# A change to a kernel

A Trainium2 kernel in raw Bass. Each change is traced through the code before it is run; then its result is given, and at the end why.

## The inputs

The reference program's inputs, by name, type and shape:

~~~text
dense_ctx: float32 [2048, 16]
ids: int32 [2048, 39]
tbl_0: float32 [1000, 16]
tbl_1: float32 [1000, 16]
tbl_2: float32 [125000, 16]
tbl_3: float32 [12500, 16]
tbl_4: float32 [1250, 16]
tbl_5: float32 [125000, 16]
tbl_6: float32 [12500, 16]
tbl_7: float32 [1250, 16]
tbl_8: float32 [1000, 16]
tbl_9: float32 [1250, 16]
tbl_10: float32 [1000, 16]
tbl_11: float32 [125000, 16]
tbl_12: float32 [1000, 16]
tbl_13: float32 [1250, 16]
tbl_14: float32 [125000, 16]
tbl_15: float32 [125000, 16]
tbl_16: float32 [125000, 16]
tbl_17: float32 [125000, 16]
tbl_18: float32 [1250, 16]
tbl_19: float32 [12500, 16]
tbl_20: float32 [1250, 16]
tbl_21: float32 [1000, 16]
tbl_22: float32 [125000, 16]
tbl_23: float32 [1000, 16]
tbl_24: float32 [1000, 16]
tbl_25: float32 [1250, 16]
tbl_26: float32 [1250, 16]
tbl_27: float32 [1000, 16]
tbl_28: float32 [125000, 16]
tbl_29: float32 [125000, 16]
tbl_30: float32 [1250, 16]
tbl_31: float32 [1000, 16]
tbl_32: float32 [1250, 16]
tbl_33: float32 [125000, 16]
tbl_34: float32 [12500, 16]
tbl_35: float32 [12500, 16]
tbl_36: float32 [125000, 16]
tbl_37: float32 [1000, 16]
tbl_38: float32 [125000, 16]
W_top1: float32 [208, 512]
b_top1: float32 [512]
W_top2: float32 [512, 256]
b_top2: float32 [256]
W_top3: float32 [256, 1]
L0_rec_W0: float32 [1521, 128]
L0_rec_W1: float32 [2496, 128]
~~~

## The kernel

This version passes the check below. Lines that stand in the diff are not repeated here, as marked.

~~~python
import concourse.bass as bass
from concourse import mybir
from contextlib import ExitStack
BATCH, FIELDS, DIM, CH, HALF = 2048, 39, 16, 128, 64
PART = 128
BLOCKS = BATCH // PART
BLOCK_COLS = PART * DIM
STEPS = 2 * BLOCKS
COLS = BLOCK_COLS // 2
DIMS = DIM // 2
BANK = 512
XROWS = 2 * FIELDS
X_BLOCK = XROWS * BLOCK_COLS
SHIFTS = [[34, 14, 30], [8, 5, 1], [15, 28, 30], [11, 0, 9], [33, 2, 24]]
# ... lines 15 to 60 stand in the diff
            out.append([c])
    return out
TCH = 5
TLAST = FIELDS * DIM - 4 * PART
H1, H2, CTX = 512, 256, 16
M1, M2 = H1 // PART, H2 // PART
KB = HALF + CTX
def cin_kernel(nc, ids, tables, ctx_t, w0a, w0b, w1, w1s, b1, b2, wt1a, wt1b, wt2, wt3, ident, out):
    fp32, fp32r, u32 = mybir.dt.float32, mybir.dt.float32r, mybir.dt.uint32
    ALU, ACT, AX = mybir.AluOpType, mybir.ActivationFunctionType, mybir.AxisListType
    with ExitStack() as ctx:
        def sb(name, shape, dt=fp32):
            return ctx.enter_context(nc.sbuf_tensor(name, shape, dt))
        def ps(name, shape):
            return ctx.enter_context(nc.psum_tensor(name, shape, fp32))
        def sem(name):
            return ctx.enter_context(nc.semaphore(name))
        x_dram = nc.dram_tensor("x_dram", [BLOCKS * XROWS * BLOCK_COLS], fp32, kind="Internal").ap()
        h_dram = nc.dram_tensor("h_dram", [2, HALF, COLS], fp32, kind="Internal").ap()
        ids_now = sb("ids_now", [PART, FIELDS], u32)
        emb = sb("emb", [PART, FIELDS * DIM])
        emb_t = sb("emb_t", [PART, TCH * PART])
        ident_sb = sb("ident_sb", [PART, PART])
        shift_x = sb("shift_x", [PART, len(SHIFTS), COLS])
        tile_x = sb("tile_x", [PART, 2, XT, COLS])
        tile_h = sb("tile_h", [PART, 2, HT, COLS])
        prod = sb("prod", [PART, RING, COLS])
        high = sb("high", [PART, HIGHS, COLS], fp32r)
        low = sb("low", [PART, LOWS, COLS], fp32r)
        cur0 = sb("cur0", [PART, 2, COLS])
# ... lines 91 to 100 stand in the diff
        wt1b_sb = sb("wt1b_sb", [KB, H1])
        wt2_sb = sb("wt2_sb", [PART, M1, H2])
        wt3_sb = sb("wt3_sb", [PART, M2])
        b1_sb = sb("b1_sb", [PART, M1])
        b2_sb = sb("b2_sb", [PART, M2])
        hid1 = sb("hid1", [PART, M1, PART])
# ... lines 107 to 130 stand in the diff
        high_made = sem("high_made")
        low_made = sem("low_made")
        w1_in = sem("w1_in")
        context_in = sem("context_in")
        weights_high = sem("weights_high")
        weights_low = sem("weights_low")
        cur0_ready = sem("cur0_ready")
        cur1_ready = sem("cur1_ready")
        feat_b_ready = sem("feat_b_ready")
        feat_a_ready = sem("feat_a_ready")
        m1_done = sem("m1_done")
        m2_done = sem("m2_done")
        m3_done = sem("m3_done")
        hid1_ready = sem("hid1_ready")
        hid2_ready = sem("hid2_ready")
# ... lines 146 to 174 stand in the diff
                    base = x_at + copy * FIELDS * BLOCK_COLS
                    full = bass.AP(x_dram.tensor, base, [[PART, PART], [PART * PART, 4], [1, PART]])
                    rest = bass.AP(x_dram.tensor, base + 4 * PART * PART, [[PART, TLAST], [1, PART]])
# ... lines 178 to 183 stand in the diff
                sp.dma_start(feat_b[HALF:, :], ctx_t[:, bass.ds(at, PART)]).then_inc(context_in, 16)
# ... lines 185 to 190 stand in the diff
            sp.dma_start(w1s_sb, w1s).then_inc(w1_in, 16)
            sp.dma_start(w1_sb[:, :, :], w1).then_inc(weights_in, 16)
            sp.dma_start(wt1a_sb[:, :], wt1a).then_inc(weights_in, 16)
            sp.dma_start(wt1b_sb[:, :], wt1b).then_inc(weights_in, 16)
            sp.dma_start(wt2_sb[:, :, :], wt2).then_inc(weights_in, 16)
# ... lines 196 to 228 stand in the diff
                load_context(context_at, b)
            body(0, True, True)
            with sp.Fori(1, BLOCKS - 2) as b:
                body(b, True, True)
            body(BLOCKS - 2, False, True)
# ... lines 234 to 255 stand in the diff
                act.wait_ge(used, l0_end)
                if not first:
                    act.wait_ge(feat_b_ready, b)
                    act.wait_ge(h_stored[p], 16 * b)
                nc.scalar.activation(cur0[:, p, :], acc0[:, :], ACT.Relu).then_inc(cur0_ready, 1)
            def relu1(b, p, l1_end, first=False):
                act.wait_ge(used, l1_end)
# ... lines 263 to 272 stand in the diff
            def hidden1(b):
                act.wait_ge(m1_done, b + 1)
                for m in range(M1):
                    last = nc.scalar.activation(hid1[:, m, :], ps_m1[:, m, :], ACT.Relu,
                                                bias=b1_sb[:, m:m + 1])
                last.then_inc(hid1_ready, 1)
            def hidden2(b):
                act.wait_ge(m2_done, b + 1)
                for m in range(M2):
                    last = nc.scalar.activation(hid2[:, m, :], ps_m2[:, m * PART:(m + 1) * PART],
                                                ACT.Relu, bias=b2_sb[:, m:m + 1])
                last.then_inc(hid2_ready, 1)
            def score(b):
                act.wait_ge(m3_done, b + 1)
                if not (isinstance(b, int) and b == 0):
                    act.wait_ge(y_stored, 16 * b)
                nc.scalar.activation(y_now[:, :], ps_m2[0:1, 3 * PART:],
# ... lines 290 to 299 stand in the diff
                    if 0 < away < RING:
                        act.wait_ge(used, n + c + 1 - away)
# ... lines 302 to 333 stand in the diff
            body(0, True, True, False, True)
            body(1, True, True, True)
            with act.Fori(2, BLOCKS - 2) as b:
                body(b, True, True, True)
            body(BLOCKS - 2, False, True, True)
            body(BLOCKS - 1, False, False, True)
            hidden1(BLOCKS - 1)
            hidden2(BLOCKS - 1)
            score(BLOCKS - 1)
            act.wait_ge(y_stored, 16 * BLOCKS)
        @block.vector
        def _(dve):
            def multiply(n, slot, group, a, b, rows):
                many = len(group)
                if not (isinstance(n, int) and n + many <= RING):
                    dve.wait_ge(used, n + many - RING)
                nc.vector.tensor_tensor(prod[0:rows, slot:slot + many, :], a, b,
                                        ALU.mult).then_inc(made, many)
            def subtract(phase, b, i, c, newest, rows):
                n, k, slot, part = begins(phase, b)
                dve.wait_ge(high_made, k + i + 1)
                away = distance(phase, b, i, LOWS)
                if away and c - away > newest - RING:
                    dve.wait_ge(used, n + c + 1 - away)
                nc.vector.tensor_tensor(low[0:rows, (part + i) % LOWS, :],
# ... lines 359 to 368 stand in the diff
                        i, c = waiting.pop(0)
                        subtract(phase, b, i, c, made_here - 1, rows)
# ... lines 371 to 388 stand in the diff
            def sum_direct(b):
                dve.wait_ge(cur0_ready, 2 * b + 2)
                if not (isinstance(b, int) and b == 0):
                    dve.wait_ge(m1_done, b)
                sum_dims(cur0[0:HALF], feat_b[0:HALF, :], feat_b_ready)
            def sum_cur1(b):
                dve.wait_ge(cur1_ready, 2 * b + 2)
                if not (isinstance(b, int) and b == 0):
                    dve.wait_ge(m1_done, b)
                sum_dims(cur1, feat_a[:, :], feat_a_ready)
            dve.wait_ge(w0_in, 32)
            nc.vector.tensor_tensor(w0_sb[:, :, :], w0_sb[:, :, :], w0b_sb, ALU.add).then_inc(w0_ready, 1)
# ... lines 401 to 409 stand in the diff
            for weights, w_high, w_low in split_weights:
# ... lines 411 to 418 stand in the diff
                steps = (BLOCK[0], BLOCK[2]) if more_h else LAST
                for p in range(2):
                    behind = {}
                    if p == 0:
# ... lines 423 to 431 stand in the diff
            with dve.Fori(2, BLOCKS - 1) as b:
                body(b, True)
            body(BLOCKS - 1, False)
            sum_cur1(BLOCKS - 1)
# ... lines 436 to 459 stand in the diff
                    for j, (stationary, moving) in enumerate(passes):
                        if j == 2:
                            pe.wait_ge(low_made, k + i + 1)
# ... lines 463 to 493 stand in the diff
                pe.wait_ge(hid1_ready, b + 1)
                if not (isinstance(b, int) and b == 0):
                    pe.wait_ge(y_ready, b)
                for m in range(M2):
                    for k in range(M1):
                        last = nc.tensor.matmul(ps_m2[:, m * PART:(m + 1) * PART],
                                                wt2_sb[:, k, m * PART:(m + 1) * PART],
                                                hid1[:, k, :], start=(k == 0), stop=(k == M1 - 1))
                last.then_inc(m2_done, 1)
            def mlp3(b):
                pe.wait_ge(hid2_ready, b + 1)
                for k in range(M2):
                    last = nc.tensor.matmul(ps_m2[0:1, 3 * PART:], wt3_sb[:, k:k + 1], hid2[:, k, :],
                                            start=(k == 0), stop=(k == M2 - 1))
# ... lines 508 to 514 stand in the diff
            def body(b, more_x, more_h, mlp, first=False):
                steps = (BLOCK[0], BLOCK[2]) if more_h else LAST
                layer1(steps[0], b, 2 * b, {MLP1: lambda: mlp1(b - 1)} if mlp else {})
                if more_h:
                    layer0(BLOCK[1], b, 2 * b + 2)
                if more_x:
                    transpose(b + 2)
                layer1(steps[1], b, 2 * b + 1, {MLP2: lambda: mlp2(b - 1)} if mlp else {})
                if mlp:
                    mlp3(b - 1)
                if more_h:
                    layer0(BLOCK[3], b, 2 * b + 3)
            body(0, True, True, False, True)
            body(1, True, True, True)
            with pe.Fori(2, BLOCKS - 2) as b:
                body(b, True, True, True)
            body(BLOCKS - 2, False, True, True)
            body(BLOCKS - 1, False, False, True)
            mlp1(BLOCKS - 1)
            mlp2(BLOCKS - 1)
            mlp3(BLOCKS - 1)
def w0_rows():
    import numpy as np
    first = np.full((K0, N0), -1)
    second = np.full((K0, N0), -1)
    seen = set()
    for c, (t, u) in enumerate(PAIRS0):
        for q in range(3):
            for r in range(FIELDS):
                i, j = (r + SHIFTS[t][q]) % FIELDS, (r + SHIFTS[u][q]) % FIELDS
                if (min(i, j), max(i, j)) in seen:
                    continue
                seen.add((min(i, j), max(i, j)))
                first[q * FIELDS + r, c] = i * FIELDS + j
                if i != j:
                    second[q * FIELDS + r, c] = j * FIELDS + i
    assert len(seen) == FIELDS * (FIELDS + 1) // 2
    return first, second
def kernel(**inputs):
    import numpy as np
    import concourse.bacc as bacc
    from concourse.bass_utils import run_bass_kernel_spmd
    def rows_of(w, at):
        padded = np.concatenate([w, np.zeros((1, w.shape[1]), w.dtype)])
        return np.ascontiguousarray(padded[at])
    a = {k: np.asarray(v) for k, v in inputs.items()}
    ids = np.ascontiguousarray(a["ids"].reshape(BLOCKS, PART, FIELDS).transpose(1, 0, 2)).reshape(PART, -1).view(np.uint32)
    w0 = np.concatenate([a["L0_rec_W0"][:, HALF:], a["L0_rec_W0"][:, :HALF]], axis=1)
    first, second = w0_rows()
    r = np.arange(PART)
    w1_at = np.stack([np.where(8 * t + r % 8 < FIELDS, (8 * t + r % 8) * HALF + 16 * u + r // 8, -1)
                      for t, u in PAIRS1], axis=1)
    wt1 = a["W_top1"]
    arrays = {
        "ids": ids,
        "ctx_t": np.ascontiguousarray(a["dense_ctx"].T),
# ... lines 571 to 577 stand in the diff
        "wt1b": np.concatenate([wt1[:HALF], wt1[HALF + CH:]]),
        "wt2": np.ascontiguousarray(a["W_top2"].reshape(M1, PART, H2).transpose(1, 0, 2)),
        "wt3": np.ascontiguousarray(a["W_top3"].reshape(M2, PART).T),
        "ident": np.eye(PART, dtype=np.float32),
    }
    nc = bacc.Bacc("TRN2", target_bir_lowering=False, num_devices=1)
    fed, aps = {}, {}
    for name, x in list(arrays.items()) + [(f"tbl_{f}", a[f"tbl_{f}"]) for f in range(FIELDS)]:
        fed[f"in_{name}"] = x
        aps[name] = nc.dram_tensor(f"in_{name}", x.shape, mybir.dt.from_np(x.dtype), kind="ExternalInput").ap()
    out = nc.dram_tensor("out_y", (1, BATCH), mybir.dt.float32, kind="ExternalOutput").ap()
    tables = [aps.pop(f"tbl_{f}") for f in range(FIELDS)]
    cin_kernel(nc, tables=tables, out=out, **aps)
    got = run_bass_kernel_spmd(nc, [fed], core_ids=[0])
    return got.results[0]["out_y"].reshape(BATCH, 1)
~~~

## The check

Each version is built for the chip and then run in the instruction-level simulator with its race detector on. The run must end, and the outputs must be finite and agree with the reference within bounds. A version can fail by a data race, a semaphore race, a deadlock, NaN or inf, wrong values, a read of memory that it has not written, or a refusal by the build. The simulator fills memory that was never written with NaN and refuses most reads of bytes that still belong to an earlier tile.

## Change 1, to the kernel above

~~~diff
--- before.py
+++ after.py
@@ -15,46 +15,45 @@
 PAIRS0 = [(0, 1), (1, 2), (2, 3), (3, 4), (0, 2), (1, 3), (4, 0)]
 K0 = 3 * FIELDS
 XT, HT = 5, 4
-PAIRS1 = [(t, u) for t in range(XT) for u in range(HT)]
+PAIRS1 = [(t, u) for u in range(HT) for t in range(XT)]
 N0, N1 = len(PAIRS0), len(PAIRS1)
+L0, L1_EVEN, L1_ODD = 0, 1, 2
+COUNT = [N0, N1, N1]
 RING = 9
-SPLIT0 = [1, 3, 4]
-SPLIT1 = [2, 5, 8, 11, 13, 16, 18]
-SPLIT = [SPLIT0, SPLIT1]
-WHOLE = [c for c in range(N1) if c not in SPLIT1]
-HIGHS, LOWS = 4, 2
+SPLIT = [[1, 3, 4], [2, 7, 9, 12, 14, 16, 18], [2, 4, 7, 9, 12, 14, 16, 18]]
+EITHER = sorted(set(SPLIT[L1_EVEN] + SPLIT[L1_ODD]))
+WHOLE = [c for c in range(N1) if c not in SPLIT[L1_EVEN] or c not in SPLIT[L1_ODD]]
+HIGHS, LOWS = 3, 3
 LAG = 2
-GROUP = 1
+GROUP = 2
 EARLY = 4
 SUM_CUR1, MLP1, SUM_DIRECT, MLP2 = 4, 7, 16, 9
 def phases(layers, n, k):
     out = []
     for layer in layers:
         out.append((layer, n, k))
-        n, k = n + (N0, N1)[layer], k + len(SPLIT[layer])
+        n, k = n + COUNT[layer], k + len(SPLIT[layer])
     return out, n, k
-PROLOGUE, N_FIRST, K_FIRST = phases([0, 0], 0, 0)
-BLOCK, n_end, k_end = phases([1, 0, 1, 0], N_FIRST, K_FIRST)
+PROLOGUE, N_FIRST, K_FIRST = phases([L0, L0], 0, 0)
+BLOCK, n_end, k_end = phases([L1_EVEN, L0, L1_ODD, L0], N_FIRST, K_FIRST)
 N_BLOCK, K_BLOCK = n_end - N_FIRST, k_end - K_FIRST
-LAST = phases([1, 1], N_FIRST, K_FIRST)[0]
+LAST = phases([L1_EVEN, L1_ODD], N_FIRST, K_FIRST)[0]
 assert N_BLOCK % RING == 0 and K_BLOCK % HIGHS == K_BLOCK % LOWS == 0
 def begins(phase, b):
     _, n, k = phase
     return n + N_BLOCK * b, k + K_BLOCK * b, n % RING, k % (HIGHS * LOWS)
 def distance(phase, b, i, slots):
-    before = PROLOGUE if isinstance(b, int) and b == 0 else BLOCK + [
-        (layer, n + N_BLOCK, k + K_BLOCK) for layer, n, k in (LAST if phase in LAST[1:] else BLOCK)]
-    if before is PROLOGUE:
-        at = {k + j: n + c for layer, n, k in PROLOGUE + BLOCK for j, c in enumerate(SPLIT[layer])}
-        mine = phase[2] + i
+    if isinstance(b, int) and b == 0:
+        some, k = PROLOGUE + BLOCK, phase[2] + i
     else:
-        at = {k + j: n + c for layer, n, k in before for j, c in enumerate(SPLIT[layer])}
-        mine = phase[2] + i + K_BLOCK
-    return at[mine] - at[mine - slots] if mine >= slots else 0
+        some, k = BLOCK + [(layer, n + N_BLOCK, k + K_BLOCK) for layer, n, k in
+                           (LAST if phase in LAST[1:] else BLOCK)], phase[2] + i + K_BLOCK
+    at = {first + j: n + c for layer, n, first in some for j, c in enumerate(SPLIT[layer])}
+    return at[k] - at[k - slots] if k >= slots else 0
 def groups(pairs, slot):
     out = []
     for c, (t, u) in enumerate(pairs):
-        neighbours = c and pairs[c - 1] == ((t - 1, u - 1) if pairs is PAIRS0 else (t, u - 1))
+        neighbours = c and pairs[c - 1] == ((t - 1, u - 1) if pairs is PAIRS0 else (t - 1, u))
         if neighbours and len(out[-1]) < GROUP and (slot + c) % RING:
             out[-1].append(c)
         else:
@@ -91,10 +90,10 @@
         cur1 = sb("cur1", [PART, 2, COLS])
         w0_sb = sb("w0_sb", [K0, N0, CH])
         w1_sb = sb("w1_sb", [PART, len(WHOLE), CH])
-        w0_high = sb("w0_high", [K0, len(SPLIT0), CH], fp32r)
-        w0_low = sb("w0_low", [K0, len(SPLIT0), CH], fp32r)
-        w1_high = sb("w1_high", [PART, len(SPLIT1), CH], fp32r)
-        w1_low = sb("w1_low", [PART, len(SPLIT1), CH], fp32r)
+        w0_high = sb("w0_high", [K0, len(SPLIT[L0]), CH], fp32r)
+        w0_low = sb("w0_low", [K0, len(SPLIT[L0]), CH], fp32r)
+        w1_high = sb("w1_high", [PART, len(EITHER), CH], fp32r)
+        w1_low = sb("w1_low", [PART, len(EITHER), CH], fp32r)
         feat_a = sb("feat_a", [PART, PART])
         feat_b = sb("feat_b", [KB, PART])
         wt1a_sb = sb("wt1a_sb", [PART, H1])
@@ -107,24 +106,31 @@
         hid2 = sb("hid2", [PART, M2, PART])
         y_now = sb("y_now", [1, PART])
         w0b_sb = prod[0:K0, 0, 0:N0 * CH].rearrange("p (c l) -> p c l", c=N0)
-        w1s_sb = prod[:, 1:3, :].rearrange("p a (c l) -> p (a c) l", l=CH)[:, 0:len(SPLIT1), :]
+        w1s_sb = prod[:, 1:3, :].rearrange("p a (c l) -> p (a c) l", l=CH)[:, 0:len(EITHER), :]
         acc0 = ps("acc0", [PART, COLS])
         acc1 = ps("acc1", [PART, COLS])
         ps_t = ps("ps_t", [PART, 2, BANK])
         ps_m1 = ps("ps_m1", [PART, M1, PART])
         ps_m2 = ps("ps_m2", [PART, BANK])
         ids_in = sem("ids_in")
+        first_ids_in = sem("first_ids_in")
         gathers_begun = sem("gathers_begun")
         gathered = sem("gathered")
+        first_rows = [sem(f"first_rows_{c}") for c in range(TCH)]
         weights_in = sem("weights_in")
         w0_in = sem("w0_in")
         w0_ready = sem("w0_ready")
         transposed = sem("transposed")
         emb_t_ready = sem("emb_t_ready")
+        first_transposed = sem("first_transposed")
+        first_emb_t = sem("first_emb_t")
         x_stored = sem("x_stored")
+        first_shift = [sem(f"first_shift_{t}") for t in range(len(SHIFTS))]
         shift_loaded = sem("shift_loaded")
         shift_loaded_1 = sem("shift_loaded_1")
-        tiles_loaded = [sem("tiles_loaded_even"), sem("tiles_loaded_odd")]
+        x_tiles_loaded = [sem("x_tiles_loaded_even"), sem("x_tiles_loaded_odd")]
+        h_tiles_loaded = [sem("h_tiles_loaded_even"), sem("h_tiles_loaded_odd")]
+        first_h = [sem(f"first_h_{u}") for u in range(HT)]
         h_stored = [sem("h_stored_even"), sem("h_stored_odd")]
         made = sem("made")
         used = sem("used")
@@ -146,29 +152,32 @@
         y_ready = sem("y_ready")
         y_stored = sem("y_stored")
         SHIFT_SEM = 16 * 3 * len(SHIFTS)
-        TILE_SEM = 16 * (XT + HT)
-        XST_SEM = 16 * 4
+        X_SEM, H_SEM = 16 * XT, 16 * HT
+        XST_SEM, FIRST_XST = 16 * 4, 16 * 2 * TCH
         GATH_SEM = 16 * FIELDS
         block = ctx.enter_context(nc.Block())
         @block.sync
         def _(sp):
-            def load_shift(x_at, p, to=shift_x, signal=shift_loaded):
+            def load_shift(x_at, p, to=shift_x, signals=[shift_loaded] * len(SHIFTS)):
                 base = x_at + p * COLS
                 for t, shifts in enumerate(SHIFTS):
                     for q, a in enumerate(shifts):
                         src = bass.AP(x_dram.tensor, base + a * BLOCK_COLS,
                                       [[BLOCK_COLS, FIELDS], [1, COLS]])
-                        sp.dma_start(to[q * FIELDS:(q + 1) * FIELDS, t, :], src).then_inc(signal, 16)
-            def load_tiles(x_at, p):
+                        sp.dma_start(to[q * FIELDS:(q + 1) * FIELDS, t, :],
+                                     src).then_inc(signals[t], 16)
+            def load_x(x_at, p):
                 base = x_at + p * COLS
+                for t in range(XT):
+                    src = bass.AP(x_dram.tensor, base + t * 8 * BLOCK_COLS,
+                                  [[0, 16], [BLOCK_COLS, 8], [1, COLS]])
+                    sp.dma_start(tile_x[:, p, t, :], src).then_inc(x_tiles_loaded[p], 16)
+            def load_h(p, signals=None):
                 for u in range(HT):
                     src = bass.AP(h_dram.tensor, p * HALF * COLS + u * 16 * COLS,
                                   [[COLS, 16], [0, 8], [1, COLS]])
-                    sp.dma_start(tile_h[:, p, u, :], src).then_inc(tiles_loaded[p], 16)
-                for t in range(XT):
-                    src = bass.AP(x_dram.tensor, base + t * 8 * BLOCK_COLS,
-                                  [[0, 16], [BLOCK_COLS, 8], [1, COLS]])
-                    sp.dma_start(tile_x[:, p, t, :], src).then_inc(tiles_loaded[p], 16)
+                    sp.dma_start(tile_h[:, p, u, :], src
+                                 ).then_inc(signals[u] if signals else h_tiles_loaded[p], 16)
             def store_x(x_at, blocks):
                 sp.wait_ge(emb_t_ready, blocks)
                 for copy in range(2):
@@ -178,6 +187,14 @@
                     sp.dma_start(full, emb_t[:, 0:4 * PART].rearrange("p (c b) -> p c b", c=4)
                                  ).then_inc(x_stored, 16)
                     sp.dma_start(rest, emb_t[0:TLAST, 4 * PART:]).then_inc(x_stored, 16)
+            def store_first_x():
+                for c in range(TCH):
+                    m = PART if c < TCH - 1 else TLAST
+                    sp.wait_ge(first_emb_t, c + 1)
+                    for copy in range(2):
+                        to = bass.AP(x_dram.tensor, copy * FIELDS * BLOCK_COLS + c * PART * PART,
+                                     [[PART, m], [1, PART]])
+                        sp.dma_start(to, emb_t[0:m, c * PART:(c + 1) * PART]).then_inc(x_stored, 16)
             def load_context(at, blocks):
                 if not isinstance(blocks, int) or blocks:
                     sp.wait_ge(m1_done, blocks)
@@ -185,6 +202,7 @@
             def store_h(p, steps):
                 sp.wait_ge(cur0_ready, steps)
                 sp.dma_start(h_dram[p], cur0[HALF:, p, :]).then_inc(h_stored[p], 16)
+            sp.dma_start(ids_now[:, :], ids[:, 0:FIELDS]).then_inc(first_ids_in, 16)
             sp.dma_start(ident_sb[:, :], ident).then_inc(weights_in, 16)
             sp.dma_start(w0_sb[:, :, :], w0a).then_inc(w0_in, 16)
             sp.dma_start(w0b_sb, w0b).then_inc(w0_in, 16)
@@ -196,33 +214,36 @@
             sp.dma_start(wt3_sb[:, :], wt3).then_inc(weights_in, 16)
             sp.dma_start(b1_sb[:, :], b1).then_inc(weights_in, 16)
             sp.dma_start(b2_sb[:, :], b2).then_inc(weights_in, 16)
-            store_x(0, 1)
-            sp.wait_ge(x_stored, XST_SEM)
-            load_shift(0, 0)
-            load_shift(0, 1, tile_x[:, 1], shift_loaded_1)
+            store_first_x()
+            sp.wait_ge(x_stored, FIRST_XST)
+            load_shift(0, 0, shift_x, first_shift)
+            load_shift(0, 1, tile_x[:, 1], [shift_loaded_1] * len(SHIFTS))
+            load_x(0, 0)
             store_h(0, 1)
             sp.wait_ge(h_stored[0], 16)
-            load_tiles(0, 0)
-            store_x(X_BLOCK, 2)
-            sp.wait_ge(x_stored, 2 * XST_SEM)
+            load_h(0, first_h)
+            store_x(X_BLOCK, 1)
+            sp.wait_ge(x_stored, FIRST_XST + XST_SEM)
             def body(b, more_x, more_h):
                 value = (lambda v: v if isinstance(v, int) else sp.snap(v))
                 x_now, x_next = value(b * X_BLOCK), value((b + 1) * X_BLOCK)
                 x_after = value((b + 2) * X_BLOCK)
                 stores_odd, stores_even = value(16 * (b + 1)), value(16 * (b + 2))
                 relus_odd, relus_even = value(2 * b + 2), value(2 * b + 3)
-                emb_blocks, x_stores = value(b + 3), value(XST_SEM * (b + 3))
+                emb_blocks, x_stores = value(b + 2), value(FIRST_XST + XST_SEM * (b + 2))
                 context_at = value(b * PART)
                 store_h(1, relus_odd)
                 if more_h:
                     load_shift(x_next, 0)
                 sp.wait_ge(h_stored[1], stores_odd)
-                load_tiles(x_now, 1)
+                load_h(1)
+                load_x(x_now, 1)
                 if more_h:
                     store_h(0, relus_even)
                     load_shift(x_next, 1)
                     sp.wait_ge(h_stored[0], stores_even)
-                    load_tiles(x_next, 0)
+                    load_h(0)
+                    load_x(x_next, 0)
                 if more_x:
                     store_x(x_after, emb_blocks)
                     sp.wait_ge(x_stored, x_stores)
@@ -234,22 +255,30 @@
             body(BLOCKS - 1, False, False)
         @block.gpsimd
         def _(pool):
-            def gather(b, first):
-                if not first:
-                    pool.wait_ge(gathered, GATH_SEM * b)
-                pool.dma_start(ids_now[:, :], ids[:, bass.ds(b * FIELDS, FIELDS)]).then_inc(ids_in, 16)
-                if not first:
-                    pool.wait_ge(transposed, b)
-                pool.wait_ge(ids_in, 16 * (b + 1))
+            def gather(b, rows_in):
+                if isinstance(b, int) and b == 0:
+                    pool.wait_ge(first_ids_in, 16)
+                else:
+                    pool.wait_ge(ids_in, 16 * b)
                 pool.sem_inc(gathers_begun, 1)
                 for f in range(FIELDS):
                     nc.gpsimd.indirect_dma_start(
                         out=emb[:, f * DIM:(f + 1) * DIM], out_offset=None, in_=tables[f],
                         in_offset=bass.IndirectOffsetOnAxis(ap=ids_now[:, f:f + 1], axis=0),
-                    ).then_inc(gathered, 16)
-            gather(0, True)
-            with pool.Fori(1, BLOCKS) as b:
-                gather(b, False)
+                    ).then_inc(rows_in(f), 16)
+            def load_ids(b):
+                pool.dma_start(ids_now[:, :], ids[:, bass.ds(b * FIELDS, FIELDS)]).then_inc(ids_in, 16)
+            gather(0, lambda f: first_rows[f // 8])
+            for c in range(TCH):
+                pool.wait_ge(first_rows[c], 16 * min(8, FIELDS - 8 * c))
+            load_ids(1)
+            pool.wait_ge(first_transposed, TCH)
+            gather(1, lambda f: gathered)
+            with pool.Fori(2, BLOCKS) as b:
+                pool.wait_ge(gathered, GATH_SEM * (b - 1))
+                load_ids(b)
+                pool.wait_ge(transposed, b - 1)
+                gather(b, lambda f: gathered)
         @block.scalar
         def _(act):
             def relu0(b, p, l0_end, first=False):
@@ -263,10 +292,16 @@
                 if not first:
                     act.wait_ge(feat_a_ready, b)
                 nc.scalar.activation(cur1[:, p, :], acc1[:, :], ACT.Relu).then_inc(cur1_ready, 1)
-            def evacuate(b, first):
-                act.wait_ge(transposed, b + 1)
-                if not first:
-                    act.wait_ge(x_stored, XST_SEM * b)
+            def evacuate_first():
+                for c in range(TCH):
+                    m = PART if c < TCH - 1 else TLAST
+                    act.wait_ge(first_transposed, c + 1)
+                    nc.scalar.activation(emb_t[0:m, c * PART:(c + 1) * PART],
+                                         ps_t[0:m, c % 2, c // 2 * PART:(c // 2 + 1) * PART],
+                                         ACT.Copy).then_inc(first_emb_t, 1)
+            def evacuate(b):
+                act.wait_ge(transposed, b)
+                act.wait_ge(x_stored, FIRST_XST + XST_SEM * (b - 1))
                 nc.scalar.activation(emb_t[:, 0:4 * PART], ps_t[:, 0, :], ACT.Copy)
                 nc.scalar.activation(emb_t[0:TLAST, 4 * PART:], ps_t[0:TLAST, 1, 0:PART],
                                      ACT.Copy).then_inc(emb_t_ready, 1)
@@ -290,10 +325,10 @@
                                      ACT.Copy).then_inc(y_ready, 1)
                 act.wait_ge(y_ready, b + 1)
                 act.dma_start(out[:, bass.ds(b * PART, PART)], y_now[:, :]).then_inc(y_stored, 16)
-            def round_high(phase, b, split, rows=PART, early=None):
+            def round_high(phase, b, rows=PART, only=None):
                 n, k, slot, part = begins(phase, b)
-                for i, c in enumerate(split):
-                    if early is not None and early != (c < EARLY):
+                for i, c in enumerate(SPLIT[phase[0]]):
+                    if only is not None and c not in only:
                         continue
                     act.wait_ge(made, n + c + 1)
                     away = distance(phase, b, i, HIGHS)
@@ -302,32 +337,34 @@
                     nc.scalar.activation(high[0:rows, (part + i) % HIGHS, :],
                                          prod[0:rows, (slot + c) % RING, :],
                                          ACT.Copy).then_inc(high_made, 1)
-            evacuate(0, True)
-            round_high(PROLOGUE[0], 0, SPLIT0, K0)
+            early, late = range(EARLY), range(EARLY, N1)
+            evacuate_first()
+            round_high(PROLOGUE[0], 0, K0)
+            round_high(PROLOGUE[1], 0, K0, range(2))
             relu0(0, 0, N0, True)
-            round_high(PROLOGUE[1], 0, SPLIT0, K0)
-            evacuate(1, False)
+            round_high(PROLOGUE[1], 0, K0, range(2, N0))
+            evacuate(1)
             act.wait_ge(weights_in, 16 * 8)
             def body(b, more_x, more_h, mlp, first=False):
                 even, odd = (BLOCK[0], BLOCK[2]) if more_h else LAST
-                round_high(even, b, SPLIT1, early=True)
+                round_high(even, b, only=early)
                 relu0(b, 1, begins(even, b)[0], first)
-                round_high(even, b, SPLIT1, early=False)
+                round_high(even, b, only=late)
                 if mlp:
                     hidden1(b - 1)
                 if more_h:
-                    round_high(BLOCK[1], b, SPLIT0, K0)
+                    round_high(BLOCK[1], b, K0)
                 relu1(b, 0, begins(even, b)[0] + N1, first)
-                round_high(odd, b, SPLIT1, early=True)
+                round_high(odd, b, only=early)
                 if more_h:
                     relu0(b + 1, 0, begins(odd, b)[0])
                 if more_x:
-                    evacuate(b + 2, False)
-                round_high(odd, b, SPLIT1, early=False)
+                    evacuate(b + 2)
+                round_high(odd, b, only=late)
                 if mlp:
                     hidden2(b - 1)
                 if more_h:
-                    round_high(BLOCK[3], b, SPLIT0, K0)
+                    round_high(BLOCK[3], b, K0)
                 relu1(b, 1, begins(odd, b)[0] + N1, first)
                 if mlp:
                     score(b - 1)
@@ -359,10 +396,13 @@
                                         prod[0:rows, (slot + c) % RING, :],
                                         high[0:rows, (part + i) % HIGHS, :].bitcast(fp32),
                                         ALU.subtract).then_inc(low_made, 1)
-            def layer(phase, b, pairs, split, operands, rows, behind={}):
+            def layer(phase, b, pairs, operands, rows, before={}, behind={}):
                 n, k, slot, part = begins(phase, b)
-                made_here, waiting = 0, list(enumerate(split))
+                made_here, waiting = 0, list(enumerate(SPLIT[phase[0]]))
                 for group in groups(pairs, slot):
+                    for c in group:
+                        if c in before:
+                            before[c]()
                     multiply(n + made_here, (slot + made_here) % RING, group, *operands(group), rows)
                     made_here += len(group)
                     while waiting and (made_here > waiting[0][1] + LAG or made_here == len(pairs)):
@@ -371,18 +411,18 @@
                     for c in group:
                         if c in behind:
                             behind[c]()
-            def layer0(phase, b, tiles):
+            def layer0(phase, b, tiles, before={}):
                 def operands(group):
                     (t, u), many = PAIRS0[group[0]], len(group)
                     return tiles[0:K0, t:t + many, :], tiles[0:K0, u:u + many, :]
-                layer(phase, b, PAIRS0, SPLIT0, operands, K0)
-            def layer1(phase, b, p, behind):
+                layer(phase, b, PAIRS0, operands, K0, before)
+            def layer1(phase, b, p, before={}, behind={}):
                 def operands(group):
                     (t, u), many = PAIRS1[group[0]], len(group)
-                    x = tile_x[:, p, t:t + 1, :]
-                    return x.broadcast_to([PART, many, COLS]) if many > 1 else x, tile_h[:, p, u:u + many, :]
-                dve.wait_ge(tiles_loaded[p], TILE_SEM * (b + 1))
-                layer(phase, b, PAIRS1, SPLIT1, operands, PART, behind)
+                    h = tile_h[:, p, u:u + 1, :]
+                    return tile_x[:, p, t:t + many, :], h.broadcast_to([PART, many, COLS]) if many > 1 else h
+                dve.wait_ge(x_tiles_loaded[p], X_SEM * (b + 1))
+                layer(phase, b, PAIRS1, operands, PART, before, behind)
             def sum_dims(cur, feat, ready):
                 nc.vector.tensor_reduce(feat, cur.rearrange("l p (d b) -> l b (p d)", d=DIMS),
                                         AX.X, ALU.add).then_inc(ready, 1)
@@ -401,9 +441,9 @@
             dve.wait_ge(w0_ready, 1)
             dve.wait_ge(w1_in, 16)
             split_weights = [(w0_sb[:, c, :], w0_high[:, i, :], w0_low[:, i, :])
-                             for i, c in enumerate(SPLIT0)]
+                             for i, c in enumerate(SPLIT[L0])]
             split_weights += [(w1s_sb[:, i, :], w1_high[:, i, :], w1_low[:, i, :])
-                              for i in range(len(SPLIT1))]
+                              for i in range(len(EITHER))]
             for weights, w_high, _ in split_weights:
                 nc.vector.tensor_copy(w_high, weights).then_inc(weights_high, 1)
             dve.wait_ge(weights_high, len(split_weights))
@@ -411,8 +451,12 @@
                 nc.vector.tensor_tensor(w_low, weights, w_high.bitcast(fp32),
                                         ALU.subtract).then_inc(weights_low, 1)
             dve.wait_ge(weights_low, len(split_weights))
-            dve.wait_ge(shift_loaded, SHIFT_SEM)
-            layer0(PROLOGUE[0], 0, shift_x)
+            dve.wait_ge(first_shift[0], 16 * 3)
+            newest = {}
+            for c, tiles in enumerate(PAIRS0):
+                newest.setdefault(max(tiles), c)
+            layer0(PROLOGUE[0], 0, shift_x,
+                   {c: lambda t=t: dve.wait_ge(first_shift[t], 16 * 3) for t, c in newest.items()})
             dve.wait_ge(shift_loaded_1, SHIFT_SEM)
             layer0(PROLOGUE[1], 0, tile_x[:, 1])
             def body(b, more_h, first=False):
@@ -423,9 +467,15 @@
                         behind[SUM_DIRECT] = lambda: sum_direct(b)
                         if not first:
                             behind[SUM_CUR1] = lambda: sum_cur1(b - 1)
-                    layer1(steps[p], b, p, behind)
+                    before = {}
+                    if isinstance(b, int) and b == 0 and p == 0:
+                        for u in range(HT):
+                            before[XT * u] = lambda u=u: dve.wait_ge(first_h[u], 16)
+                    else:
+                        dve.wait_ge(h_tiles_loaded[p], H_SEM * (b + p))
+                    layer1(steps[p], b, p, before, behind)
                     if more_h:
-                        dve.wait_ge(shift_loaded, SHIFT_SEM * (2 * b + 2 + p))
+                        dve.wait_ge(shift_loaded, SHIFT_SEM * (2 * b + 1 + p))
                         layer0(BLOCK[2 * p + 1], b, shift_x)
             body(0, True, True)
             body(1, True)
@@ -436,24 +486,36 @@
         @block.tensor
         def _(pe):
             def transpose(b):
-                pe.wait_ge(gathered, GATH_SEM * (b + 1))
-                if not (isinstance(b, int) and b == 0):
-                    pe.wait_ge(emb_t_ready, b)
+                first = isinstance(b, int) and b == 0
+                if not first:
+                    pe.wait_ge(gathered, GATH_SEM * b)
+                    if isinstance(b, int) and b == 1:
+                        pe.wait_ge(first_emb_t, TCH)
+                    else:
+                        pe.wait_ge(emb_t_ready, b - 1)
                 for c in range(TCH):
                     m = PART if c < TCH - 1 else TLAST
-                    last = nc.tensor.transpose(ps_t[0:m, c // 4, c % 4 * PART:(c % 4 + 1) * PART],
+                    if first:
+                        pe.wait_ge(first_rows[c], m)
+                        if c >= 2:
+                            pe.wait_ge(first_emb_t, c - 1)
+                    bank, at = (c % 2, c // 2) if first else (c // 4, c % 4)
+                    last = nc.tensor.transpose(ps_t[0:m, bank, at * PART:(at + 1) * PART],
                                                emb[:, c * PART:c * PART + m], ident_sb[:, :])
-                last.then_inc(transposed, 1)
-            def layer(phase, b, acc, whole, w_high, w_low, split, count, rows, behind={}):
+                    if first:
+                        last.then_inc(first_transposed, 1)
+                if not first:
+                    last.then_inc(transposed, 1)
+            def layer(phase, b, acc, whole, w_high, w_low, split, rows, behind={}):
                 n, k, slot, part = begins(phase, b)
-                for c in range(count):
+                for c in range(COUNT[phase[0]]):
                     here = prod[0:rows, (slot + c) % RING]
-                    if c in split:
-                        i = split.index(c)
+                    if c in SPLIT[phase[0]]:
+                        i, w = SPLIT[phase[0]].index(c), split.index(c)
                         there = high[0:rows, (part + i) % HIGHS]
                         pe.wait_ge(high_made, k + i + 1)
-                        passes = [(w_high[:, i, :], there), (w_low[:, i, :], there),
-                                  (w_high[:, i, :], low[0:rows, (part + i) % LOWS])]
+                        passes = [(w_high[:, w, :], there), (w_low[:, w, :], there),
+                                  (w_high[:, w, :], low[0:rows, (part + i) % LOWS])]
                     else:
                         pe.wait_ge(made, n + c + 1)
                         passes = [(whole(c), here)]
@@ -463,31 +525,32 @@
                         for half in range(COLS // BANK):
                             cols = slice(half * BANK, (half + 1) * BANK)
                             last = nc.tensor.matmul(acc[:, cols], stationary, moving[:, cols],
-                                                    start=(c == 0), stop=(c == count - 1))
+                                                    start=(c == 0), stop=(c == COUNT[phase[0]] - 1))
                     last.then_inc(used, 1)
                     if c in behind:
                         behind[c]()
             def layer0(phase, b, steps_before):
                 if not isinstance(steps_before, int) or steps_before:
                     pe.wait_ge(cur0_ready, steps_before)
-                layer(phase, b, acc0, lambda c: w0_sb[:, c, :], w0_high, w0_low, SPLIT0, N0, K0)
+                layer(phase, b, acc0, lambda c: w0_sb[:, c, :], w0_high, w0_low,
+                      SPLIT[L0], K0)
             def layer1(phase, b, steps_before, behind):
                 if not isinstance(steps_before, int) or steps_before:
                     pe.wait_ge(cur1_ready, steps_before)
                 layer(phase, b, acc1, lambda c: w1_sb[:, WHOLE.index(c), :], w1_high, w1_low,
-                      SPLIT1, N1, PART, behind)
+                      EITHER, PART, behind)
             def mlp1(b):
-                pe.wait_ge(feat_a_ready, b + 1)
                 pe.wait_ge(feat_b_ready, b + 1)
                 pe.wait_ge(context_in, 16 * (b + 1))
                 if not (isinstance(b, int) and b == 0):
                     pe.wait_ge(hid1_ready, b)
                 for m in range(M1):
                     cols = slice(m * PART, (m + 1) * PART)
-                    nc.tensor.matmul(ps_m1[:, m, :], wt1a_sb[:, cols], feat_a[:, :],
+                    nc.tensor.matmul(ps_m1[:, m, :], wt1b_sb[:, cols], feat_b[:, :],
                                      start=True, stop=False)
-                    last = nc.tensor.matmul(ps_m1[:, m, :], wt1b_sb[:, cols],
-                                            feat_b[:, :],
+                    if m == 0:
+                        pe.wait_ge(feat_a_ready, b + 1)
+                    last = nc.tensor.matmul(ps_m1[:, m, :], wt1a_sb[:, cols], feat_a[:, :],
                                             start=False, stop=True)
                 last.then_inc(m1_done, 1)
             def mlp2(b):
@@ -508,7 +571,7 @@
                 last.then_inc(m3_done, 1)
             pe.wait_ge(weights_in, 16 * 8)
             transpose(0)
-            pe.wait_ge(weights_low, len(SPLIT0) + len(SPLIT1))
+            pe.wait_ge(weights_low, len(SPLIT[L0]) + len(EITHER))
             layer0(PROLOGUE[0], 0, 0)
             layer0(PROLOGUE[1], 0, 1)
             transpose(1)
@@ -571,7 +634,7 @@
         "w0a": rows_of(w0, first),
         "w0b": rows_of(w0, second),
         "w1": rows_of(a["L0_rec_W1"], w1_at[:, WHOLE]),
-        "w1s": rows_of(a["L0_rec_W1"], w1_at[:, SPLIT1]),
+        "w1s": rows_of(a["L0_rec_W1"], w1_at[:, EITHER]),
         "b1": np.ascontiguousarray(a["b_top1"].reshape(M1, PART).T),
         "b2": np.ascontiguousarray(a["b_top2"].reshape(M2, PART).T),
         "wt1a": np.ascontiguousarray(wt1[HALF:HALF + CH]),
~~~

### Trace

1. Inventory, in diff order.
- Constants: PAIRS1 becomes u-major, SPLIT gets three lists, HIGHS/LOWS go 4/2 to 3/3, GROUP goes 1 to 2; `distance` and `groups` are rewritten.
- Buffers: `w1_high`, `w1_low` and the `w1s_sb` view use EITHER.
- Semaphores: `first_*` are added and tile semaphores split into x and h.
- SP: per-chunk first store, split tile loads, ids loaded by SP.
- Pool: `gather`/`load_ids`.
- ACT: `evacuate_first`, `round_high(only)`, new prologue order.
- DVE: `before` waits, new operands.
- PE: alternating banks of `ps_t`, weight index `w`, mlp1 order.
- Host: `w1s` uses EITHER.

2. Constants. N0=7 and N1=20. Split lengths are 3, 7, 8. N_BLOCK=54, divisible by 9; K_BLOCK=7+3+8+3=21, divisible by 3, so the assert holds. EITHER has 8 entries, with 4 only in odd. WHOLE has 13 entries, 4 included, because 4 is absent from the even list. Even c=4 takes `WHOLE.index(4)`; odd c=4 takes `split.index(4)` in EITHER. Host arrays use the same lists and the same PAIRS1, so values match.

3. Space, bytes per partition. shift_x 20480, tile_x 40960, tile_h 32768, prod 36864, high+low 24576, cur0+cur1 16384: 172032. w0_sb 3584, w1_sb 6656, w0 high/low 3072, w1 high/low 8192: 193536. ids 156, emb 2496, emb_t 2560, ident 512, feats 1024: 200284. wt1a/wt1b 4096, wt2 4096, wt3/b1/b2 32, hid1 2048, hid2 1024, y_now 512: 212092. Rounding the small ones to 32 bytes gives about 212160. The Trainium skill's SBUF page gives about 208 KiB usable, 212992. It fits with under 1 KiB left. PSUM: 2+2+2+1+1=8 banks, unchanged. `w1s_sb` needs 1024 columns of the 2048 in prod slots 1-2.

4. First gather. Fields go to `first_rows[f // 8]`, giving 128 four times and 112 last. PE waits `first_rows[c], m` with m=128 or TLAST=112, and chunk c holds exactly fields 8c to 8c+7. Could `load_ids(1)` overwrite ids in use? Pool first waits for all five full counts. `gather(1)` overwrites emb after `first_transposed, TCH`. For b=2, Pool waits gathered 624, loads ids, waits transposed 1, then `ids_in` 32. For b=15, it waits gathered 14*624 and `ids_in` 240, and 15 loads exist. Counts agree.

5. `ps_t` banks in the first transpose: chunks 0..4 take bank 0,1,0,1,0 at 0,0,1,1,2. Chunk 2 waits `first_emb_t` 1 (chunk 0 read out), chunk 3 waits 2, chunk 4 waits 3. ACT reads chunk c only after `first_transposed` c+1. While chunk 2 is written to bank 0, ACT may only read chunk 1 in bank 1. `transpose(1)` waits `first_emb_t` 5; `transpose(2)` waits `emb_t_ready` 1. No same-bank overlap remains.

6. Stores. `store_first_x` issues 10 DMAs, 160 = FIRST_XST, at c*128*128 with row step 128, which equals the old layout. `evacuate(1)` waits 160 before overwriting emb_t. Block 1 ends at 224. SP body(b) waits `emb_t_ready` b+2 and 160+64*(b+2); for b=0 that is 2 and 288, and `evacuate(2)` waits 224. SP issues the next group only after waiting for the previous one, so counts do not mix.

7. Tile loads. x waits 80*(b+1): `load_x(0,0)` gives 80, body(0) gives 160 for b=1. h waits 64*(b+p): even b=0 is covered by `first_h[u]` at c=0,5,10,15; b=1 needs 64 from body(0). Odd b=0 needs 64. Shift waits 240*(2b+1+p): first 240 from body(0). Could `load_x(x_now, 1)` overwrite tile_x[:,1] while PROLOGUE[1] reads it? SP has waited cur0_ready 2, whose relu0 waited used 14. `load_h(0)` follows cur0_ready 2b+3, which waited used at the start of odd, past the even layer. Closed.

8. DVE groups. Even starts at slot 14%9=5: [0,1] [2,3] [4] [5,6] [7,8] [9] [10,11] [12] [13,14] [15,16] [17,18] [19]. No group crosses slot 8 to 0 or a u boundary, so `tile_x[..., t:t+many, :]` with a broadcast h is right. `made` rises by many only when both slots are written, and the multiply waits `n + many - RING`. `newest` maps tiles 1,2,3,4 to pairs 0,1,2,3, tile 0 is waited for before; all waits of a group precede its multiply.

9. Rings of 3. PROLOGUE[1], c=1: away=8-1=7, ACT waits used 2. Odd c=2: 43-35=8, and ACT waits for item 35 to be used. Odd c=9 to c=2 is 7. Where away reaches 9, the multiply's own used wait already covers it; the DVE test `c - away > newest - RING` is the exact complement. LAST odd begins at n=34, k=13; `distance` selects LAST for it, while LAST[0] equals BLOCK[0]. High reuse also clears the DVE's read, since used follows low_made.

10. Does any engine order cycle? ACT runs PROLOGUE[1] c=1 before relu0(0,0): it needs made 9, whose multiply needs no used, and DVE gets there once PROLOGUE[0]'s highs exist. PE waits for cur0_ready 1 afterwards. SP issues shift_loaded_1's loads before `store_h(0, 1)`. Middle block: even c=7 on PE waits feat_a_ready, produced behind DVE c=4, whose relu1 came before ACT's early rounding. DVE c=16 needs relu0(b,1), ahead of the late rounding, and m1_done from c=7. Odd c=4 is late, behind `evacuate(b + 2)`, which needs transposes that PE does before odd and a store from SP's previous body. Subtract c is issued by made c+4 at most, needing used no higher than c-5. Last block: flush at `made_here == len(pairs)` finds its highs. No cycle.

11. mlp1: wt1b with start=True, then wt1a with stop=True, for each m in turn. The skill's PSUM page says `first_mm` clears the whole bank's bits, but each m's group is finished before the next starts. PE waits for both features before using each.

12. Weights: PE waits weights_low 3+8=11, and DVE makes 11; w_high was waited for before w_low.

13. Weighing. No fault was followed to a failure. The riskiest new accesses are the alternating-bank first transposes, closed by `pe.wait_ge(first_emb_t, c - 1)`, and the tight SBUF total, closed by the sum in step 3. The forecast is a pass.

Verdict before the run: it passes the check (chance of passing: 88 in 100).

### Result

The version passed the check.

## Why change 1 passed

A near version failed with a data race:

~~~text
PsumBankConflict: PSUM bank conflict (core 0): PE WRITE(ps_t) and the earlier Activation READ(ps_t) both use PSUM bank 4, partitions 0-31, and nothing orders them: the earlier instruction is Activation instruction #1 and engine PE is only synchronized with Activation instructions through #0.
Prior Instruction I-899 : ACT Activation wait:S[first_transposed]>=1 out=[dt.float32@emb_t_set:[[640, 128], [1, 128]]] in=[dt.float32@ps_t_set:[[1024, 128], [1, 128]], 0, 1, 0] func=ActivationFunctionType.Copy  update:S[first_emb_t]++1
[cut]
~~~

From that version to this one:

~~~diff
--- before.py
+++ after.py
@@ -114,4 +114,5 @@
         ps_m2 = ps("ps_m2", [PART, BANK])
         ids_in = sem("ids_in")
+        first_ids_in = sem("first_ids_in")
         gathers_begun = sem("gathers_begun")
         gathered = sem("gathered")
@@ -202,5 +203,5 @@
                 sp.wait_ge(cur0_ready, steps)
                 sp.dma_start(h_dram[p], cur0[HALF:, p, :]).then_inc(h_stored[p], 16)
-            sp.dma_start(ids_now[:, :], ids[:, 0:FIELDS]).then_inc(ids_in, 16)
+            sp.dma_start(ids_now[:, :], ids[:, 0:FIELDS]).then_inc(first_ids_in, 16)
             sp.dma_start(ident_sb[:, :], ident).then_inc(weights_in, 16)
             sp.dma_start(w0_sb[:, :, :], w0a).then_inc(w0_in, 16)
@@ -256,5 +257,8 @@
         def _(pool):
             def gather(b, rows_in):
-                pool.wait_ge(ids_in, 16 * (b + 1))
+                if isinstance(b, int) and b == 0:
+                    pool.wait_ge(first_ids_in, 16)
+                else:
+                    pool.wait_ge(ids_in, 16 * b)
                 pool.sem_inc(gathers_begun, 1)
                 for f in range(FIELDS):
@@ -294,5 +298,5 @@
                     act.wait_ge(first_transposed, c + 1)
                     nc.scalar.activation(emb_t[0:m, c * PART:(c + 1) * PART],
-                                         ps_t[0:m, c // 4, c % 4 * PART:(c % 4 + 1) * PART],
+                                         ps_t[0:m, c % 2, c // 2 * PART:(c // 2 + 1) * PART],
                                          ACT.Copy).then_inc(first_emb_t, 1)
             def evacuate(b):
@@ -494,5 +498,8 @@
                     if first:
                         pe.wait_ge(first_rows[c], m)
-                    last = nc.tensor.transpose(ps_t[0:m, c // 4, c % 4 * PART:(c % 4 + 1) * PART],
+                        if c >= 2:
+                            pe.wait_ge(first_emb_t, c - 1)
+                    bank, at = (c % 2, c // 2) if first else (c // 4, c % 4)
+                    last = nc.tensor.transpose(ps_t[0:m, bank, at * PART:(at + 1) * PART],
                                                emb[:, c * PART:c * PART + m], ident_sb[:, :])
                     if first:
~~~

The riskiest place is the first block's transposes. ACT now empties `ps_t` chunk by chunk while PE is still filling it.

In the kernel before the change, `act.wait_ge(transposed, b + 1)` let ACT read only after all five transposes, and `pe.wait_ge(emb_t_ready, b)` held the next block back.

The near version put chunks 0 to 3 in one bank (`c // 4`) and had no PE wait on ACT between chunks. The message names that bank, 4. The earlier access is ACT's read at offset 0 after `first_transposed` reached 1, which is chunk 0. PE was synchronized only "through #0". The PE write is not printed; it is likely chunk 1.

In this version `bank, at = (c % 2, c // 2)` puts chunks 0 to 4 in banks 0, 1, 0, 1, 0 of `ps_t`. `pe.wait_ge(first_emb_t, c - 1)` makes chunk c wait until chunk c-2, the last in its bank, has been read. ACT reads from the same places. `pe.wait_ge(first_emb_t, TCH)` closes the handover to `transpose(1)`.

The deciding rule is that two engines must not touch one PSUM bank and quadrant unordered, even at different columns. The message shows it, and the Trainium skill's page "PSUM — Partial Sum Buffer" states it for the chip.

The trace in hindsight. The forecast was right. Step 5 decided it: chunk 2 waits for 1, chunk 3 for 2, chunk 4 for 3, and ACT can then be reading only the other bank. 

Recounted: the SBUF sum is 212092 bytes against about 208 KiB. The rings give distances of 7, 8 and 7. The even layer's groups split at c=4 and c=13. The id loads reach 15, or 240.

The build settles the doubt about the narrow space in step 3. The simulator run shows no deadlock for step 10, and values within bounds for the remapped weights of steps 2 and 12. A chip run is not run.

To carry over. When a change lets one engine drain PSUM chunk by chunk while TensorE still writes later chunks, list the bank of each chunk. Check that every write waits for the last read in its own bank, and that both engines use the same mapping.
